# A change to a kernel

A Trainium2 kernel in raw Bass. Each change is traced through the code before it is run; then its result is given, and at the end why.

## The inputs

From the reference program:

~~~python
kernel_name = 'mk_audio_tower_d2_tok_audfeat1024_r4_413e8f'
~~~

The reference program's inputs, by name, type and shape:

~~~text
x: float32 [8, 128, 256]
L0_tok_W: float32 [256, 128]
L0_tok_b: float32 [256]
L0_attn_Wq: float32 [256, 256]
L0_attn_Wk: float32 [256, 256]
L0_attn_Wv: float32 [256, 256]
L0_attn_Wo: float32 [256, 256]
L0_attn_bo: float32 [256]
L0_ffn_gate_w: float32 [8, 256]
L0_ffn_gate_b: float32 [8]
L0_ffn_w1: float32 [8, 256, 1024]
L0_ffn_b1: float32 [8, 1024]
L0_ffn_w2: float32 [8, 1024, 256]
L0_ffn_b2: float32 [8, 256]
L1_attn_ln_gamma: float32 [256]
L1_attn_ln_beta: float32 [256]
L1_attn_Wq: float32 [256, 256]
L1_attn_bq: float32 [256]
L1_attn_Wk: float32 [256, 256]
L1_attn_bk: float32 [256]
L1_attn_Wv: float32 [256, 256]
L1_attn_bv: float32 [256]
L1_attn_Wo: float32 [256, 256]
L1_attn_bo: float32 [256]
L1_attn_mu: float32 [1, 1, 1, 1]
L1_ffn_weight: float32 [256, 256]
L1_ffn_bias: float32 [256]
~~~

## The kernel

This version passes the check below. Parts that the changes do not touch are left out, as marked.

~~~python
from contextlib import ExitStack
import concourse.bass as bass
from concourse import mybir
F32 = mybir.dt.float32
BF16 = mybir.dt.bfloat16
I32 = mybir.dt.int32
U32 = mybir.dt.uint32
U8 = mybir.dt.uint8
ALU = mybir.AluOpType
ACT = mybir.ActivationFunctionType
AX = mybir.AxisListType.X
P = 128
B, C_IN, T = 8, 128, 256
D, HEADS = 256, 16
DH = D // HEADS
# ... lines 16 to 19 left out
EXPERTS, HID = 8, 1024
HC = HID // P
TOPK = 2
PAIRS = HEADS // 2
# ... lines 24 to 37 left out
ROWS = SLOTS6 * DH
SHIFT_ROW = ROWS
# ... lines 40 to 45 left out
def stages(batch, first, last):
    return not isinstance(batch, int) or first <= batch <= last
# ... lines 48 to 54 left out
def tower_kernel(nc, a, out):
    with ExitStack() as ctx:
# ... lines 57 to 62 left out
        identb = sb("identb", [P, P], BF16)
        causal = sb("causal", [P, P], BF16)
# ... lines 65 to 79 left out
        before = sb("before", [P, P], BF16)
# ... lines 81 to 142 left out
        assert used[0] <= B2_BYTES + 4 * W2_BYTES
        used[0] = B2_BYTES + EARLY * W2_BYTES
        xin = carve([2, T], F32, 4)
        decay = carve([T], F32, 4)
        xs = carve([T], F32, 4)
        fw = carve([T], F32, 4)
        bw = carve([T], F32, 4)
        ew = carve([T], F32, 4)
        xh = carve([QT, D], F32, 4)
        x2h = carve([2, QT, D], F32, 4)
        xT = carve([DC, T], F32, 4)
        x2T = carve([DC, T], F32, 4)
        qkp = [carve([3, DC, T], BF16, 2) for _ in range(2)]
        qkr = [carve([DC, T], F32, 4) for _ in range(2)]
        stackq = carve([2, HEADS, T], BF16, 2)
        stackk = carve([2, HEADS, T], BF16, 2)
        vaug = carve([2, QT, HEADS, 32], F32, 4)
        mx = carve([HEADS, 3], F32, 4)
        mxn = carve([HEADS, 3], F32, 4)
        mneg = carve([QT, HEADS], BF16, 2)
        mT = carve([T], BF16, 2)
        probs = carve([PAIRS, 2, 3 * P], F32, 4)
        oa = carve([4, T], F32, 4)
        rr = carve([QT, HEADS], F32, 4)
        onat = carve([QT, D], F32, 4)
        oT = carve([DC, T], F32, 4)
        used[0] = B2_BYTES + EXPERTS * W2_BYTES
        w1b = carve([W1_BUFS, DC, HID], F32, 4)
        xt_in = carve([2, D], F32, 4)
        xtT = carve([2, DC, P], F32, 4)
        hidT = carve([2, HC, P], F32, 4)
        yt = carve([2, D], F32, 4)
        b1c = carve([2, HC], F32, 4)
        used[0] = 0
        first = carve([2, PAIRS, 2, 512], F32, 4)
        second = carve([4, 2, 512], F32, 4)
        stackq1 = carve([2, HEADS, T], BF16, 2)
        stackk1 = carve([2, HEADS, T], BF16, 2)
        n_y = w0T[:, 0:TOPK]
        n_xh = carve([QT, D], F32, 4)
        n_xT = carve([DC, T], F32, 4)
        n_qkp = [carve([3, DC, T], BF16, 2) for _ in range(2)]
        n_qkr = [carve([DC, T], F32, 4) for _ in range(2)]
        n_vaug = carve([2, QT, HEADS, 32], F32, 4)
        n_oa = carve([4, T], F32, 4)
        n_rr = carve([QT, HEADS], F32, 4)
        n_onat = carve([QT, D], F32, 4)
        n_oT = carve([DC, T], F32, 4)
        n_gate = carve([QT, TOPK], F32, 4)
        n_mom = carve([2, QT, 2], F32, 4)
        n_bst = carve([2, QT, 6], F32, 4)
        n_veps = carve([2, QT], F32, 4)
        n_rs = carve([2, QT], F32, 4)
        x3 = carve([TILES, D], F32, 4)
        amax = carve([2, QT], F32, 4)
        used[0] = 0
        w8 = carve([DC, D], F32, 4)
        amaxes = carve([2], F32, 4)
        amax_r = carve([2], F32, 4)
        scale_r = carve([4], F32, 4)
        scales = carve([4], F32, 4)
        f_y = carve([2, QT, D], F32, 4)
        f_e = carve([2, QT, D], I32, 4)
        f_t = carve([2, QT, D], F32, 4)
        f_q = carve([2, QT, D], BF16, 2)
        f_qT = carve([2, DC, T], BF16, 2)
        f_o = carve([2, QT, D], BF16, 2)
        f_out = carve([2, QT, D], F32, 4)
        psum = ctx.enter_context(nc.psum_tensor("psum", [P, 8, 512], F32))
        area = [psum[:, 0:2, :], psum[:, 2:4, :]]
        area3 = [*area, psum[:, 4:6, :]]
        pv_out = psum[:, 4:6, :].rearrange("p a (b t) -> p (a b) t", b=2)
        misc = [psum[:, 6, :], psum[:, 7, :]]
        turned = psum[:, 4:6, :]
        xg = nc.dram_tensor("xg", (EXPERTS * CAP, D), F32, kind="Internal").ap()
        yg = nc.dram_tensor("yg", (SLOTS, D), F32, kind="Internal").ap()
        names = """w_in settle consts ones_done wT_mm wT_done
# ... lines 220 to 226 stand in the diff
            ypos_done comb_done n_mv n_eps n_rstd n_stat n_xh n_xT_mm n_xT_done n_q_mm n_k_mm n_v_mm
            n_qh n_kh n_qr n_kr n_qm n_km n_ql n_kl n_v_done n_stkq n_stkk set_done
            s1_mm f1_done s2_mm f2_done prodD prodP n_pv n_oa n_ot1 n_rr n_on n_ot2 n_oT n_wo n_hbo n_h3
            m_stat m_mv m_eps m_rstd x3_done am_done
            q_step w8_in am_mm am_row sc_mm sc_done qz_y qz_q fT_mm fT_done f_mm f_o f_out""".split()
        scat = [sem(f"scat{u}") for u in range(2)]
        x_ld = [sem(f"x_ld{u}") for u in range(2)]
        w1_ld = [sem(f"w1_ld{n}") for n in range(W1_BUFS)]
        y_st = [sem(f"y_st{u}") for u in range(2)]
        o_out = [sem(f"o_out{u}") for u in range(2)]
        y_in = [sem(f"y_in{u}") for u in range(2)]
        S = {n: sem(n) for n in names}
        x_in = [sem(f"x_in{u}") for u in range(2)]
        LAST = B - 1
        def upto(eng, name, b, each=1):
            wait(eng, S[name], each * ((min(b, LAST) if isinstance(b, int) else b) + 1))
        def parity_count(k, u, d):
            return k + (u + d) // 2 + 1
        def dispatched(k, u, d):
            n = parity_count(k, u, d)
            return 16 + 16 * TOPK * QT * (max(n, 0) if isinstance(n, int) else n)
        def row(v):
            return v.rearrange("(o d) -> o d", o=1)
        def settled(eng):
            eng.sem_inc(S["settle"], 1)
        def batches(eng, iteration):
            for b in range(-2, 2):
                iteration(b, b % 2, b // 2)
            with eng.Fori(0, (B - 4) // 2) as it:
                for u in range(2):
                    iteration(it * 2 + (2 + u), u, it + 1)
            for b in range(B - 2, B + 2):
                iteration(b, b % 2, b // 2)
        def load_w1(sp, i):
            e = sp.value_load(tile_e[0:1, i:i + 1], min_val=0, max_val=EXPERTS - 1)
            sp.dma_start(w1b[:, i % W1_BUFS], a["L0_ffn_w1"][one(e), :, :].rearrange("o (c p) n -> p (o c) n", p=P)
                         ).then_inc(w1_ld[i % W1_BUFS], 16)
        TILE_E_STEP = 14
        with nc.Block() as block:
            @block.sync
            def _(sp):
                for i, name in enumerate(["L0_attn_Wq", "L0_attn_Wk", "L0_attn_Wv", "L0_attn_Wo", "L1_attn_Wq",
                                          "L1_attn_Wk", "L1_attn_Wv", "L1_attn_Wo"]):
                    sp.dma_start(wraw[:, i], a[name].rearrange("(j p) i -> p j i", p=P)).then_inc(S["w_in"], 16)
                sp.dma_start(wraw[:, 8, :, 0:C_IN],
                             a["L0_tok_W"].rearrange("(j p) i -> p j i", p=P)).then_inc(S["w_in"], 16)
                sp.dma_start(graw[0:EXPERTS, :], a["L0_ffn_gate_w"]).then_inc(S["w_in"], 16)
                sp.dma_start(b1raw[0:EXPERTS, :], a["L0_ffn_b1"]).then_inc(S["w_in"], 16)
                for dst, name in ((tok_b, "L0_tok_b"), (bo0, "L0_attn_bo"), (bv1, "L1_attn_bv"),
                                  (bo1, "L1_attn_bo"), (ffn_b, "L1_ffn_bias")):
                    sp.dma_start(dst[:], row(a[name]).to_broadcast(list(dst.shape))).then_inc(S["w_in"], 16)
                with nc.allow_non_contiguous_dma(reason="256 scalars each, one per partition"):
                    for i, name in enumerate(["L1_attn_ln_gamma", "L1_attn_ln_beta", "L1_attn_bq", "L1_attn_bk"]):
                        if i < 2:
                            sp.dma_start(cols[:, i, :], a[name].rearrange("(j p) -> p j", p=P)).then_inc(S["w_in"], 16)
                            continue
                        for j in range(DC):
                            sp.dma_start(cols[:, i, j:j + 1], a[name][j * P:(j + 1) * P].rearrange("(h d o) -> d h o", h=HALVES, o=1)
                                         ).then_inc(S["w_in"], 16)
                def load_w2(e):
                    sp.dma_start(w2s[:, e], a["L0_ffn_w2"][e].rearrange("(c p) n -> p c n", p=P)).then_inc(S["w_exp"], 16)
                def load_b2():
                    sp.dma_start(b2r, a["L0_ffn_b2"].rearrange("(o e) d -> o e d", o=1).to_broadcast([P, EXPERTS, D])
                                 ).then_inc(S["w_exp"], 16)
                def load_x(b, u, k):
                    wait(sp, S["scans_done"], 2 * (b - 1))
                    sp.dma_start(xin[:, u, :], a["x"][one(b), :, :].rearrange("o c t -> c (o t)")).then_inc(x_in[u], 16)
                def spread(b, u, part, which, done, landed):
                    sp.wait_ge(done, b + 1)
                    if part == 0 and which == 0:
                        settled(sp)
                        wait(sp, S["st_mm"], PAIRS * (b - 1))
                    stack = (stackq, stackk)[which]
                    for slot in (Q_SLOTS, K_SLOTS)[which][part]:
                        sp.dma_start(stack[DH * slot:DH * (slot + 1), u].rearrange("d h t -> d (h t)"),
                                     qkp[which][:, part].rearrange("p j t -> p (j t)")).then_inc(landed, 16)
                def iteration(b, u, k):
                    if stages(b + 2, 0, LAST):
                        load_x(b + 2, u, k + 1)
                    if isinstance(b, int) and b == 0:
                        load_w2(0)
                        load_w2(4)
                        load_w2(5)
                    if isinstance(b, int) and b == 1:
                        sp.wait_ge(S["wT_mm"], 11)
                        for e in range(1, 4):
                            load_w2(e)
                        load_b2()
                    if stages(b, 0, LAST):
                        sp.wait_ge(S["mT_done"], b + 1)
                        sp.dma_start(stackq[SHIFT_ROW:SHIFT_ROW + 1, u], mT[0:HEADS, :]).then_inc(S["mrow"], 16)
                    if stages(b + 1, 0, LAST):
                        v = 1 - u
                        spread(b + 1, v, 0, 0, S["qh_done"], S["stk_q"])
                        spread(b + 1, v, 0, 1, S["kh_done"], S["stk_k"])
                        spread(b + 1, v, 1, 0, S["qm_done"], S["stk_q"])
                        spread(b + 1, v, 1, 1, S["km_done"], S["stk_k"])
                        spread(b + 1, v, 2, 0, S["ql_done"], S["stk_q"])
                        spread(b + 1, v, 2, 1, S["kl_done"], S["stk_k"])
                batches(sp, iteration)
                sp.wait_ge(S["p_step"], TILE_E_STEP)
                load_w2(6)
                for i in range(W1_BUFS):
                    load_w1(sp, i)
                sp.wait_ge(S["set_done"], 1)
                for u in range(2):
                    sp.wait_ge(scat[u], 16 + 16 * TOPK * QT * B // 2)
                for e in range(EXPERTS):
                    n = sp.value_load(cnt[0:1, e:e + 1], min_val=0, max_val=TOKENS)
                    sp.dma_start(xg[bass.ds(n + e * CAP, P), :], zeros[:]).then_inc(S["zfill"], 16)
                sp.wait_ge(S["zfill"], 16 * EXPERTS)
            @block.gpsimd
            def _(pool):
                pool.dma_start(gate_b[:], row(a["L0_ffn_gate_b"]).to_broadcast([P, EXPERTS])).then_inc(scat[0], 16)
                pool.dma_start(neg_mu[:], a["L1_attn_mu"].rearrange("a b c d -> (a b) (c d)").to_broadcast([P, 1])
                               ).then_inc(scat[1], 16)
                pool.memset(zeros[:], 0.0).then_inc(S["set_done"], 1)
                pool.memset(ident[:], 0.0).then_inc(S["consts"], 1)
                pool.memset(identb[:], 0.0).then_inc(S["consts"], 1)
                pool.memset(causal[:], 0.0).then_inc(S["consts"], 1)
                pool.memset(half_exp[:], -0.5).then_inc(S["consts"], 1)
                pool.memset(before[:], 0.0).then_inc(S["consts"], 1)
                pool.memset(onesb[:], 1.0).then_inc(S["consts"], 1)
                pool.memset(ones_row[:], 1.0).then_inc(S["consts"], 1)
                pool.memset(ones8[:], 1.0).then_inc(S["consts"], 1)
                pool.memset(run[:], 0.0).then_inc(S["consts"], 1)
                pool.iota(iota8[:], pattern=[[1, EXPERTS]], base=0, channel_multiplier=0,
                          allow_small_or_imprecise_dtypes=True).then_inc(S["consts"], 1)
                pool.iota(iota_t[:], pattern=[[1, MOE_TILES]], base=0, channel_multiplier=0,
                          allow_small_or_imprecise_dtypes=True).then_inc(S["consts"], 1)
                pool.wait_ge(S["consts"], 11)
                pool.affine_select(out=before[:], in_=before[:], compare_op=ALU.is_ge, fill=1.0, base=0,
                                   pattern=[[-1, P]], channel_multiplier=1).then_inc(S["consts"], 1)
                for m in (ident, identb):
                    pool.affine_select(out=m[:], in_=m[:], compare_op=ALU.not_equal, fill=1.0, base=0,
                                       pattern=[[-1, P]], channel_multiplier=1).then_inc(S["consts"], 1)
                pool.affine_select(out=causal[:], in_=causal[:], compare_op=ALU.is_ge, fill=NEG, base=0,
                                   pattern=[[-1, P]], channel_multiplier=1).then_inc(S["consts"], 1)
                def norm_scale(b, n, got, s_eps, s_rstd):
                    pool.wait_ge(got, QT * (b + 1))
                    settled(pool)
                    pool.tensor_scalar(veps[:, n, :], mv[:, n, :, 1], LN_EPS, None, ALU.add).then_inc(s_eps, 1)
                    pool.wait_ge(s_eps, b + 1)
                    pool.tensor_tensor(rstd[:, n, :], veps[:, n, :], half_exp[:], ALU.pow).then_inc(s_rstd, 1)
                def iteration(b, u, k):
                    if stages(b - 1, 0, LAST):
                        pool.wait_ge(S["xh_done"], QT * b)
                        v = h[:, bass.ds((b - 1) * QT, QT), :]
                        pool.tensor_tensor(v, v, bo0[:].rearrange("p (o d) -> p o d", o=1).to_broadcast([P, QT, D]),
                                           ALU.add).then_inc(S["hbo_done"], 1)
                    if stages(b + 2, 0, LAST):
                        norm_scale(b + 2, 0, S["mv1"], S["veps1"], S["rstd1"])
                    if stages(b - 1, 0, LAST):
                        norm_scale(b - 1, 1, S["mv2"], S["veps2"], S["rstd2"])
                    if stages(b - 2, 0, LAST):
                        pool.wait_ge(S["xslot_done"], b)
                        settled(pool)
                        for c in range(TOPK):
                            for q in range(QT):
# ... lines 386 to 391 stand in the diff
                pool.dma_start(w2s[:, EXPERTS - 1], a["L0_ffn_w2"][EXPERTS - 1].rearrange("(c p) n -> p c n", p=P)
                               ).then_inc(S["w_late"], 16)
            @block.scalar
            def _(act):
                for n in range(8):
                    act.wait_ge(S["wT_mm"], n + 1)
                    src = misc[n % 2].rearrange("p (k o) -> p k o", o=P)
                    w = (w0T, w1T)[n // 4][:, n % 4].rearrange("p c (j o) -> p (c j) o", o=P)
                    if n % 4 < 2:
                        src = src.rearrange("p k (h d) -> p k d h", h=HALVES)
                        w = w.rearrange("p k (d h) -> p k d h", h=HALVES)
                    act.activation(w, src, ACT.Copy, scale=DH ** -0.5 if n % 4 == 0 else 1.0).then_inc(S["wT_done"], 1)
                act.wait_ge(S["wT_mm"], 9)
                act.activation(tok_wT[:], misc[0][:, 0:D], ACT.Copy, scale=0.5).then_inc(S["wT_done"], 1)
                act.wait_ge(S["wT_mm"], 10)
                act.copy(gate_wT[:].rearrange("p c e -> p (c e)"), misc[1][:, 0:DC * EXPERTS]).then_inc(S["wT_done"], 1)
                act.wait_ge(S["wT_mm"], 11)
                act.copy(b1T[:].rearrange("p c e -> p (c e)"), misc[0][:, 0:HC * EXPERTS]).then_inc(S["wT_done"], 1)
                act.mul(cols[:, 2, :], cols[:, 2, :], DH ** -0.5).then_inc(S["wT_done"], 1)
                act.wait_ge(scat[1], 16)
                act.mul(neg_mu[:], neg_mu[:], -1.0).then_inc(S["wT_done"], 1)
                def iteration(b, u, k):
                    v = 1 - u
                    if stages(b + 1, 0, LAST):
                        act.wait_ge(S["xT_mm"], b + 2)
                        wait(act, S["v_mm"], b + 1)
                        act.copy(xT.rearrange("p c t -> p (c t)"), misc[1]).then_inc(S["xT_done"], 1)
                    if stages(b - 2, 0, LAST):
                        act.wait_ge(S["xt2_mm"], b - 1)
                        act.copy(x2T.rearrange("p c t -> p (c t)"), misc[0]).then_inc(S["xt2_done"], 1)
                    if stages(b, 0, LAST):
                        act.wait_ge(S["mT_mm"], b + 1)
                        wait(act, S["mrow"], 16 * b)
                        act.copy(mT[0:HEADS, :], misc[0].bitcast(BF16)[0:HEADS, 0:T]).then_inc(S["mT_done"], 1)
                    if stages(b + 1, 0, LAST):
                        act.wait_ge(S["q_mm"], b + 2)
                        wait(act, S["stk_q"], 16 * SLOTS6 * (b + 1))
                        act.copy(qkp[0][:, 0].rearrange("p c t -> p (c t)"), misc[0]).then_inc(S["qh_done"], 1)
                        act.wait_ge(S["k_mm"], b + 2)
                        wait(act, S["stk_k"], 16 * SLOTS6 * (b + 1))
                        act.copy(qkp[1][:, 0].rearrange("p c t -> p (c t)"), misc[1]).then_inc(S["kh_done"], 1)
                    if stages(b - 2, 0, LAST):
                        act.wait_ge(S["gl_done"], b - 1)
                        act.activation(g_e[:], g_l[:], ACT.Exp).then_inc(S["ge_done"], 1)
                    if stages(b + 1, 0, LAST):
                        act.wait_ge(S["v_mm"], b + 2)
                        wait(act, S["pv_mm"], 4 * b)
                        act.copy(vaug[:, v, :, :, 0:DH],
                                 turned[:, 0, :].rearrange("p (q h d) -> p q h d", q=QT, h=HEADS)).then_inc(S["v_done"], 1)
                        act.wait_ge(S["qr_done"], b + 2)
                        act.copy(qkp[0][:, 1], qkr[0]).then_inc(S["qm_done"], 1)
                        act.wait_ge(S["kr_done"], b + 2)
                        act.copy(qkp[1][:, 1], qkr[1]).then_inc(S["km_done"], 1)
                    if stages(b - 1, 0, LAST):
                        act.wait_ge(S["ot2_mm"], b)
                        wait(act, S["wo_mm"], b - 1)
                        act.copy(oT.rearrange("p c t -> p (c t)"), turned[:, 1, :]).then_inc(S["oT_done"], 1)
                    for p in range(PAIRS):
                        if stages(b, 0, LAST):
                            act.wait_ge(S["st_mm"], PAIRS * b + p + 1)
                            wait(act, S["pv_mm"], 4 * (b - 1) + p // 2 + 1)
                            act.activation(probs[:, p], area[p % 2][:, :, 0:3 * P], ACT.Exp).then_inc(S["exp_done"], 1)
                    if stages(b, 0, LAST):
                        act.wait_ge(S["pv_mm"], 4 * (b + 1))
                        wait(act, S["ot1_mm"], b)
                        act.copy(oa, pv_out).then_inc(S["oa_done"], 1)
                batches(act, iteration)
            @block.vector
            def _(dve):
                dve.memset(decay, 1.0 - ALPHA).then_inc(S["ones_done"], 1)
                dve.memset(vaug[:, :, :, :, DH:32], 1.0).then_inc(S["ones_done"], 1)
                dve.memset(xslot[:], 0).then_inc(S["xslot_done"], 1)
                dve.memset(stackk[SHIFT_ROW:SHIFT_ROW + 1], 1.0).then_inc(S["ones_done"], 1)
                dve.wait_ge(S["ones_done"], 3)
                def split_rest(b, which, first, rest):
                    dve.wait_ge(first, b + 1)
                    dve.tensor_tensor(qkr[which], misc[which].rearrange("p (c t) -> p c t", c=DC), qkp[which][:, 0],
                                      ALU.subtract).then_inc(rest, 1)
# ... lines 470 to 472 left out
                def statistics(b, n, s_stat, s_mv):
                    settled(dve)
# ... lines 475 to 477 left out
                    settled(dve)
                    for q in range(QT):
                        dve.bn_aggr(mv[:, n, q, :], bst[:, n, q, :]).then_inc(s_mv, 1)
                def normalise(b, n, dst, s_rstd, s_out):
                    dve.wait_ge(s_rstd, b + 1)
                    for q in range(QT):
                        dve.tensor_scalar(dst(q), h[:, one(b * QT + q), :], mv[:, n, q, 0:1], rstd[:, n, q:q + 1],
# ... lines 485 to 487 left out
                def link(g, ins):
                    step[0] += 1
                    ins.then_inc(S["g_step"], 1)
                    dve.wait_ge(S["g_step"], g * GATE_STEPS + step[0])
                def gate_logits(g):
# ... lines 493 to 497 left out
                    ins = dve.tensor_tensor(g_l[:], misc[1][:, 0:QT * EXPERTS].rearrange("p (q e) -> p q e", q=QT),
                                            over(gate_b[:], 1, QE), ALU.add)
                    link(g, ins)
                    link(g, dve.tensor_reduce(g_m[:, 0, :], g_l[:], AX, ALU.max))
                    dve.tensor_tensor(g_l[:], g_l[:], over(g_m[:, 0, :], 2, QE), ALU.subtract).then_inc(S["gl_done"], 1)
                def choose_experts(g):
# ... lines 504 to 508 left out
                    settled(dve)
                    for q in range(QT):
                        ins = dve.max(top[:, q, :], g_p[:, q, :])
                    link(g, ins)
                    settled(dve)
                    for q in range(QT):
                        ins = dve.max_index(topi[:, q, :], top[:, q, :], g_p[:, q, :])
                    link(g, ins)
# ... lines 517 to 536 left out
                def iteration(b, u, k):
                    if stages(b, 0, LAST):
                        wait(dve, S["mneg_done"], 2 * b)
                        for p in range(PAIRS):
                            dve.wait_ge(S["sn_mm"], PAIRS * b + p + 1)
# ... lines 542 to 544 left out
                        dve.wait_ge(S["mx_done"], PAIRS * (b + 1))
# ... lines 546 to 565 left out
                    if stages(b - 1, 0, LAST):
                        dve.wait_ge(S["ot1_mm"], b)
                        wait(dve, S["ot2_mm"], b - 1)
                        wait(dve, S["on_done"], QT * (b - 1))
                        o1 = turned.rearrange("p q (h c) -> p q h c", c=32)
                        for q in range(QT):
                            dve.reciprocal(rr[:, q, :], o1[:, q, :, DH]).then_inc(S["rr_done"], 1)
                        for q in range(QT):
                            dve.wait_ge(S["rr_done"], QT * (b - 1) + q + 1)
                            dve.tensor_tensor(onat[:, q].rearrange("p (j h d) -> p h j d", j=DC, d=DH),
                                              o1[:, q, :, 0:DH].rearrange("p (h j) d -> p h j d", j=DC),
                                              rr[:, q, :].rearrange("p (h j o) -> p h j o", j=DC, o=1).to_broadcast([P, HALVES, DC, DH]),
                                              ALU.mult).then_inc(S["on_done"], 1)
# ... lines 579 to 599 left out
                    if stages(b - 1, 0, LAST):
                        dve.wait_ge(S["wo_mm"], b)
# ... lines 602 to 614 left out
                def chain(ins):
                    steps[0] += 1
                    ins.then_inc(S["p_step"], 1)
                    dve.wait_ge(S["p_step"], steps[0])
                tiles, end, start, base, offset = (pl[:, i, :] for i in range(1, 6))
# ... lines 620 to 625 left out
                chain(dve.tensor_scalar(base, start, float(P), None, ALU.mult))
                chain(dve.scalar_tensor_tensor(out=offset, in0=iota8[:], scalar=float(CAP), in1=base, op0=ALU.mult,
                                               op1=ALU.subtract))
                ME = [1, MOE_TILES, EXPERTS]
                chain(dve.tensor_tensor(owner[:], over(iota_t[:], 2, ME), over(start[0:1], 1, ME), ALU.is_ge))
# ... lines 631 to 634 left out
                chain(dve.tensor_copy(tile_e[:], tile_f[:]))
                assert steps[0] == TILE_E_STEP
                chain(dve.tensor_scalar(iota_t[:], iota_t[:], float(P), None, ALU.mult))
                chain(dve.tensor_tensor(owned[:], over(iota_t[:], 2, ME), over(offset[0:1], 1, ME), ALU.add))
                chain(dve.tensor_tensor(owned[:], owned[:], owner[:], ALU.mult))
                chain(dve.tensor_reduce(tile_f[:], owned[:], AX, ALU.add))
                chain(dve.tensor_copy(tile_row[:], tile_f[:]))
            @block.tensor
            def _(pe):
                pe.wait_ge(S["w_in"], 22 * 16)
                pe.wait_ge(S["consts"], 15)
                for n in range(8):
                    if n >= 2:
                        pe.wait_ge(S["wT_done"], n - 1)
                    for c in range(DC):
                        for j in range(DC):
                            mm = pe.transpose(misc[n % 2][:, c * D + j * P:c * D + (j + 1) * P],
                                              wraw[:, n, j, c * P:(c + 1) * P], ident[:])
                    mm.then_inc(S["wT_mm"], 1)
                pe.wait_ge(S["wT_done"], 7)
                for j in range(DC):
                    mm = pe.transpose(misc[0][:, j * P:(j + 1) * P], wraw[:, 8, j, 0:P], ident[:])
                mm.then_inc(S["wT_mm"], 1)
                pe.wait_ge(S["wT_done"], 8)
                for c in range(DC):
                    mm = pe.transpose(misc[1][:, c * EXPERTS:(c + 1) * EXPERTS], graw[0:EXPERTS, c * P:(c + 1) * P],
                                      ident[0:EXPERTS, 0:EXPERTS])
                mm.then_inc(S["wT_mm"], 1)
                pe.wait_ge(S["wT_done"], 9)
                for c in range(HC):
                    mm = pe.transpose(misc[0][:, c * EXPERTS:(c + 1) * EXPERTS], b1raw[0:EXPERTS, c * P:(c + 1) * P],
                                      ident[0:EXPERTS, 0:EXPERTS])
                mm.then_inc(S["wT_mm"], 1)
                pe.wait_ge(S["wT_done"], 13)
                pe.wait_ge(S["ones_done"], 3)
                def turn(bank, src, done):
                    for c in range(DC):
                        for q in range(QT):
                            mm = pe.transpose(bank[:, c * T + q * P:c * T + (q + 1) * P], src(q, c), ident[:])
                    mm.then_inc(done, 1)
                def project_rows(bank, w, done):
                    for j in range(DC):
                        for c in range(DC):
                            mm = pe.matmul(bank[:, j * T:(j + 1) * T], w0T[:, w, c, j * P:(j + 1) * P], xT[:, c, :],
                                           start=(c == 0), stop=(c == DC - 1))
                    mm.then_inc(done, 1)
                def project_tokens(bank, x, w, done):
                    for q in range(QT):
                        for c in range(DC):
                            mm = pe.matmul(bank[:, q * D:(q + 1) * D], x[:, c, q * P:(q + 1) * P], w(c),
                                           start=(c == 0), stop=(c == DC - 1))
                    mm.then_inc(done, 1)
                def scores_for_max(b, u):
                    pe.wait_ge(S["stk_q"], 16 * SLOTS6 * (b + 1))
                    pe.wait_ge(S["stk_k"], 16 * SLOTS6 * (b + 1))
                    for p in range(PAIRS):
                        if p < 2:
                            wait(pe, S["exp_done"], PAIRS * b - 1 + p)
                        elif p == 2:
                            wait(pe, S["oa_done"], b)
                        else:
                            pe.wait_ge(S["mx_done"], PAIRS * b + p - 2)
                        for i in range(2):
                            hd = 2 * p + i
                            dst = area3[p % 3][:, i, :]
                            pe.matmul(dst[:, 0:T], stackq[0:ROWS, u, hd, P:T], stackk[0:ROWS, u, hd, :],
                                      start=True, stop=False)
                            pe.matmul(dst[:, P:T], identb[:], causal[:], start=False, stop=True)
                            pe.matmul(dst[:, T:T + P], stackq[0:ROWS, u, hd, 0:P], stackk[0:ROWS, u, hd, 0:P],
                                      start=True, stop=False)
                            mm = pe.matmul(dst[:, T:T + P], identb[:], causal[:], start=False, stop=True)
                        mm.then_inc(S["sn_mm"], 1)
                def shifted_scores(b, u, p):
                    if p < 2:
                        pe.wait_ge(S["mx_done"], PAIRS * b + 7 + p)
                    else:
                        pe.wait_ge(S["exp_done"], PAIRS * b + p - 1)
                    for i in range(2):
# ... lines 713 to 726 stand in the diff
                    if g == 2:
                        wait(pe, S["oT_done"], b)
                    for kt in range(QT):
                        for i in range(4):
                            pr = probs[:, 2 * g + i // 2, i % 2]
                            dst = pv_out[32 * i:32 * i + 32, g]
                            mm = pe.matmul(dst if kt == 0 else dst[:, P:T], vaug[:, u, kt, head_of(4 * g + i), :],
                                           pr[:, 0:T] if kt == 0 else pr[:, T:T + P], start=(kt == 0), stop=(kt == 1))
                    mm.then_inc(S["pv_mm"], 1)
                def iteration(b, u, k):
                    if stages(b + 1, 0, LAST):
                        pe.wait_ge(S["xh_done"], QT * (b + 2))
                        wait(pe, S["h1_done"], b - 1)
                        turn(misc[1], lambda q, c: xh[:, q, c * P:(c + 1) * P], S["xT_mm"])
                    if stages(b, 0, LAST):
                        scores_for_max(b, u)
                    if stages(b - 2, 0, LAST):
                        pe.wait_ge(S["xn_done"], QT * (b - 1))
                        wait(pe, S["xslot_done"], b - 1)
                        upto(pe, "h0_done", b + 1)
                        turn(misc[0], lambda q, c: x2h[:, u, q, c * P:(c + 1) * P], S["xt2_mm"])
                    if stages(b - 1, 0, LAST):
                        pe.wait_ge(S["oa_done"], b)
                        if stages(b, 0, LAST):
                            pe.wait_ge(S["mx_done"], PAIRS * b + 6)
                        for q in range(QT):
                            for g in range(4):
                                mm = pe.transpose(turned[:, q, g * P:(g + 1) * P], oa[:, g, q * P:(q + 1) * P], ident[:])
                        mm.then_inc(S["ot1_mm"], 1)
                    if stages(b, 0, LAST):
                        pe.wait_ge(S["mneg_done"], 2 * (b + 1))
                        wait(pe, S["xt2_done"], b - 1)
                        for q in range(QT):
                            mm = pe.transpose(misc[0].bitcast(BF16)[0:HEADS, q * P:(q + 1) * P], mneg[:, q, :], identb[:])
                        mm.then_inc(S["mT_mm"], 1)
                    if stages(b - 2, 0, LAST):
                        pe.wait_ge(S["xt2_done"], b - 1)
                        upto(pe, "xT_done", b + 1)
                        for q in range(QT):
                            for c in range(DC):
                                mm = pe.matmul(misc[1][:, q * EXPERTS:(q + 1) * EXPERTS], x2T[:, c, q * P:(q + 1) * P],
                                               gate_wT[:, c, :], start=(c == 0), stop=(c == DC - 1))
                        mm.then_inc(S["lg_mm"], 1)
                    if stages(b + 1, 0, LAST):
                        pe.wait_ge(S["xT_done"], b + 2)
                        wait(pe, S["mT_done"], b + 1)
                        project_rows(misc[0], 0, S["q_mm"])
                        wait(pe, S["gl_done"], b - 1)
                        project_rows(misc[1], 1, S["k_mm"])
                        wait(pe, S["on_done"], QT * b)
                        project_tokens(turned[:, 0, :], xT, lambda c: w0T[:, 2, c, :], S["v_mm"])
                    if stages(b - 1, 0, LAST):
                        pe.wait_ge(S["on_done"], QT * b)
                        turn(turned[:, 1, :], lambda q, c: onat[:, q, c * P:(c + 1) * P], S["ot2_mm"])
                    if stages(b, 0, LAST):
                        pe.wait_ge(S["mrow"], 16 * (b + 1))
                        shifted_scores(b, u, 0)
                        shifted_scores(b, u, 1)
                    if stages(b + 2, 0, LAST):
                        pe.wait_ge(S["ew_done"], b + 3)
                        upto(pe, "qr_done", b + 1)
                        for q in range(QT):
                            mm = pe.matmul(misc[0][:, q * D:(q + 1) * D], ew[:, q * P:(q + 1) * P], tok_wT[:],
                                           start=True, stop=True)
                        mm.then_inc(S["tok_mm"], 1)
                    for g in range(4):
                        if g < 3 and stages(b, 0, LAST):
                            shifted_scores(b, u, 2 * g + 2)
                            shifted_scores(b, u, 2 * g + 3)
                        if g == 1 and stages(b - 1, 0, LAST):
                            pe.wait_ge(S["oT_done"], b)
                            upto(pe, "kr_done", b + 1)
                            project_tokens(misc[1], oT, lambda c: w0T[:, 3, c, :], S["wo_mm"])
                        if g == 3 and stages(b - 2, 0, LAST):
                            pe.wait_ge(S["hsum_done"], b - 1)
                            upto(pe, "h0_done", b + 2)
                            E = EXPERTS
                            pe.matmul(misc[0][:, 0:E], before[:], hsum[:, 0, :], start=True, stop=True)
# ... lines 805 to 817 left out
        with nc.Block() as block:
# ... lines 819 to 835 left out
            HALF = HC // 2
            @block.scalar
            def _(act):
                def iteration(i, u):
                    v = 1 - u
                    if has(i + 1):
# ... lines 842 to 844 left out
                        for c in range(HALF):
                            ins = act.activation(hidT[:, v, c, :], psum[:, 2 * v, c * P:(c + 1) * P], ACT.Relu,
                                                 bias=b1c[:, v, c:c + 1])
                        ins.then_inc(S["reluA"], 1)
# ... lines 849 to 854 left out
            def _(dve):
# ... lines 856 to 865 left out
                def iteration(i, u):
                    v = 1 - u
                    if has(i + 1):
# ... lines 869 to 874 left out
                        for c in range(HALF, HC):
                            ins = dve.tensor_scalar(hidT[:, v, c, :], psum[:, 2 * v + 1, (c - HALF) * P:(c - HALF + 1) * P],
                                                    b1c[:, v, c:c + 1], 0.0, ALU.add, ALU.max)
                        ins.then_inc(S["reluD"], 1)
# ... lines 879 to 923 left out
        def products_made(eng, b, p):
            if p < 0:
                b, p = b - 1, p + PAIRS
            if p in POOL_PAIRS:
                wait(eng, S["prodP"], len(POOL_PAIRS) * b + POOL_PAIRS.index(p) + 1)
            else:
                mine = [x for x in range(PAIRS) if x not in POOL_PAIRS]
                wait(eng, S["prodD"], len(mine) * b + mine.index(p) + 1)
        with nc.Block() as block:
            @block.sync
            def _(sp):
                def spread(b, u, part, which, done, landed):
                    sp.wait_ge(done, b + 1)
                    if part == 0 and which == 0:
                        settled(sp)
                        wait(sp, S["s2_mm"], PAIRS * (b - 1))
# ... lines 940 to 953 left out
            def _(pool):
                def norm_scale(b, n, got, s_eps, s_rstd):
                    pool.wait_ge(got, QT * (b + 1))
                    settled(pool)
# ... lines 958 to 961 left out
                def multiply(b, u, p):
                    pool.wait_ge(S["f2_done"], PAIRS * b + p + 1)
                    pool.tensor_tensor(first[:, u, p], first[:, u, p], second[:, p % 4], ALU.mult).then_inc(S["prodP"], 1)
                def iteration(b, u, k):
                    if stages(b + 2, 0, LAST):
                        pool.wait_ge(S["ypos_done"], 2 * (b + 3))
                        wait(pool, S["comb_done"], 4 * (b + 2))
                        settled(pool)
# ... lines 970 to 988 left out
            def _(act):
# ... lines 990 to 994 left out
                def iteration(b, u, k):
                    v = 1 - u
                    def pass1(p):
                        if stages(b, 0, LAST):
                            act.wait_ge(S["s1_mm"], PAIRS * b + p + 1)
                            function(first[:, u, p], area[p % 2], FIRST[u]).then_inc(S["f1_done"], 1)
                    def high(which, got, landed, done):
                        act.wait_ge(got, b + 2)
                        wait(act, landed, 16 * SLOTS6 * (b + 1))
                        for j in range(DC):
                            ins = act.activation(n_qkp[which][:, 0, j], misc[which][:, j * T:(j + 1) * T], ACT.Identity,
                                                 bias=cols[:, 2 + which, j:j + 1])
                        ins.then_inc(done, 1)
# ... lines 1008 to 1017 left out
                    if stages(b + 1, 0, LAST):
                        act.wait_ge(S["n_xT_mm"], b + 2)
                        wait(act, S["n_v_mm"], b + 1)
                        for c in range(DC):
                            ins = act.activation(n_xT[:, c], misc[1][:, c * T:(c + 1) * T], ACT.Identity,
                                                 scale=cols[:, 0, c:c + 1], bias=cols[:, 1, c:c + 1])
                        ins.then_inc(S["n_xT_done"], 1)
# ... lines 1025 to 1040 left out
                    if stages(b, 0, LAST):
                        for p in range(PAIRS):
                            act.wait_ge(S["s2_mm"], PAIRS * b + p + 1)
# ... lines 1044 to 1047 left out
            def _(dve):
                dve.memset(n_vaug[:, :, :, :, DH:32], 1.0).then_inc(S["set_done"], 1)
                dve.memset(amax[:, 1], 0.0).then_inc(S["set_done"], 1)
                def statistics(b, n, s_stat, s_mv):
                    settled(dve)
# ... lines 1053 to 1055 left out
                    settled(dve)
                    for q in range(QT):
                        dve.bn_aggr(n_mom[:, n, q, :], n_bst[:, n, q, :]).then_inc(s_mv, 1)
                def split_rest(b, which, got, rest):
                    dve.wait_ge(got, b + 1)
                    for j in range(DC):
                        ins = dve.scalar_tensor_tensor(out=n_qkr[which][:, j], in0=misc[which][:, j * T:(j + 1) * T],
                                                       scalar=cols[:, 2 + which, j:j + 1], in1=n_qkp[which][:, 0, j],
                                                       op0=ALU.add, op1=ALU.subtract)
                    ins.then_inc(rest, 1)
# ... lines 1066 to 1068 left out
                def multiply(b, u, p):
                    dve.wait_ge(S["f2_done"], PAIRS * b + p + 1)
                    dve.tensor_tensor(first[:, u, p], first[:, u, p], second[:, p % 4], ALU.mult).then_inc(S["prodD"], 1)
                def iteration(b, u, k):
# ... lines 1073 to 1129 left out
                    for p in range(PAIRS):
                        if p not in POOL_PAIRS and stages(b, 0, LAST):
                            multiply(b, u, p)
                    if stages(b - 1, 0, LAST):
# ... lines 1134 to 1140 left out
                        settled(dve)
# ... lines 1142 to 1147 left out
            def _(pe):
# ... lines 1149 to 1166 left out
                def scores(b, u, p, done):
                    for i in range(2):
                        hd = 2 * p + i
                        for kt in range(QT):
                            mm = pe.matmul(area[p % 2][:, i, kt * T:(kt + 1) * T],
                                           stackk1[0:ROWS, u, hd, kt * P:(kt + 1) * P], stackq1[0:ROWS, u, hd, :],
# ... lines 1173 to 1186 left out
                def iteration(b, u, k):
                    v = 1 - u
                    def pass1(p):
                        if stages(b, 0, LAST):
# ... lines 1191 to 1193 left out
                            if p < 2:
                                wait(pe, S["f2_done"], PAIRS * b - 1 + p)
                            else:
                                pe.wait_ge(S["f1_done"], PAIRS * b + p - 1)
# ... lines 1198 to 1236 left out
                    if stages(b, 0, LAST):
                        for p in range(PAIRS):
                            if p < 2:
                                pe.wait_ge(S["f1_done"], PAIRS * b + 7 + p)
                            else:
                                pe.wait_ge(S["f2_done"], PAIRS * b + p - 1)
# ... lines 1243 to 1248 left out
        with nc.Block() as block:
# ... lines 1250 to 1266 left out
            def _(act):
# ... lines 1268 to 1277 left out
                for n in range(B + 1):
# ... lines 1279 to 1283 left out
                    dst = fqT[:] if n == 0 else f_qT[:, n % 2]
                    act.copy(dst.rearrange("p c t -> p (c t)"), psum[:, 2 + n % 2, 0:T].bitcast(BF16)).then_inc(S["fT_done"], 1)
            @block.vector
            def _(dve):
                steps = [0]
                def chain(ins):
                    steps[0] += 1
                    ins.then_inc(S["q_step"], 1)
# ... lines 1292 to 1333 left out
            def _(pe):
# ... lines 1335 to 1341 left out
                for n in range(B + 1):
# ... lines 1343 to 1346 left out
                    for c in range(DC):
                        for q in range(QT):
                            mm = pe.transpose(psum[:, 2 + u, 0:T].bitcast(BF16)[:, c * T + q * P:c * T + (q + 1) * P],
                                              f_q[:, u, q, c * P:(c + 1) * P], identb[:])
# ... lines 1351 to 1380 left out
~~~

## The check

Each version is built for the chip and then run in the instruction-level simulator with its race detector on. The run must end, and the outputs must be finite and agree with the reference within bounds. A version can fail by a data race, a semaphore race, a deadlock, NaN or inf, wrong values, a read of memory that it has not written, or a refusal by the build. The simulator fills memory that was never written with NaN and refuses most reads of bytes that still belong to an earlier tile.

## Change 1, to the kernel above

~~~diff
--- before.py
+++ after.py
@@ -220,7 +220,7 @@
             xs_done scans_done ew_done tok_mm h0_done stat1 mv1 veps1 rstd1 xh_done xT_mm xT_done
             q_mm k_mm v_mm qh_done kh_done v_done qr_done kr_done qm_done km_done ql_done kl_done
             stk_q stk_k sn_mm mxn_done mx_done mneg_done mT_mm mT_done mrow
-            st_mm exp_done pv_mm oa_done ot1_mm rr_done on_done ot2_mm oT_done wo_mm
+            st_mm exp_done sel_done pv_mm oa_done ot1_mm rr_done on_done ot2_mm oT_done wo_mm
             hbo_done h1_done stat2 mv2 veps2 rstd2 xn_done xt2_mm xt2_done lg_mm gl_done ge_done g_step hsum_done rk_mm xslot_done
             w_exp p_step zfill w_late bias_done pos_step
             tx_mm xtT_done l1_lo l1_hi reluA reluD l2_mm y_ev
@@ -386,6 +386,14 @@
                                 pool.indirect_dma_start(
                                     out=xg, out_offset=bass.IndirectOffsetOnAxis(ap=xslot[:, c, q:q + 1], axis=0),
                                     in_=x2h[:, u, q, :], in_offset=None).then_inc(scat[u], 16)
+                    if stages(b, 0, LAST):
+                        for p in range(PAIRS):
+                            pool.wait_ge(S["exp_done"], PAIRS * b + p + 1)
+                            for n in (0, T):
+                                diagonal = probs[:, p, :, n:n + P]
+                                ins = pool.affine_select(out=diagonal, in_=diagonal, compare_op=ALU.is_ge, fill=0.0, base=0,
+                                                         pattern=[[0, 2], [1, P]], channel_multiplier=-1)
+                            ins.then_inc(S["sel_done"], 1)
                 batches(pool, iteration)
                 for u in range(2):
                     pool.wait_ge(scat[u], 16 + 16 * TOPK * QT * B // 2)
@@ -713,14 +721,12 @@
                         hd = 2 * p + i
                         dst = area[p % 2][:, i, :]
                         pe.matmul(dst[:, 0:T], stackk[0:ROWS + 1, u, hd, 0:P], stackq[0:ROWS + 1, u, hd, :],
-                                  start=True, stop=False)
-                        pe.matmul(dst[:, 0:P], causal[:], identb[:], start=False, stop=True)
-                        pe.matmul(dst[:, T:T + P], stackk[0:ROWS + 1, u, hd, P:T], stackq[0:ROWS + 1, u, hd, P:T],
-                                  start=True, stop=False)
-                        mm = pe.matmul(dst[:, T:T + P], causal[:], identb[:], start=False, stop=True)
+                                  start=True, stop=True)
+                        mm = pe.matmul(dst[:, T:T + P], stackk[0:ROWS + 1, u, hd, P:T], stackq[0:ROWS + 1, u, hd, P:T],
+                                       start=True, stop=True)
                     mm.then_inc(S["st_mm"], 1)
                 def weigh_values(b, u, g):
-                    pe.wait_ge(S["exp_done"], PAIRS * b + 2 * g + 2)
+                    pe.wait_ge(S["sel_done"], PAIRS * b + 2 * g + 2)
                     if g == 0:
                         upto(pe, "v_done", b + 1)
                         wait(pe, S["on_done"], QT * b)
~~~

### Trace

1. The diff, hunk by hunk.
 - Names: adds semaphore `sel_done`.
 - Pool `iteration`: at its end, for batch b and each of 8 pairs, waits `exp_done`, runs two `affine_select` in place on `probs[:, p, :, n:n + P]` (n = 0 and n = T = 256), and increments `sel_done` on the second.
 - PE `shifted_scores`: drops the two causal matmuls into `area[p % 2]` (banks 0-1 or 2-3). Each remaining matmul is `start=True, stop=True`.
 - PE `weigh_values`: the wait on `exp_done` >= 8b+2g+2 becomes `sel_done` >= 8b+2g+2.

2. Is the new mask the same one? `causal` is built from `pattern=[[-1, P]], channel_multiplier=1`, so causal[p, j] = NEG for j > p. As the stationary operand against `identb` it gave out[k, q] = causal[q, k], which is NEG for k > q. The new select keeps -k + q >= 0 and writes 0.0 for k > q. Columns 0:128 hold keys 0-127 against queries 0-127, and 256:384 hold keys 128-255 against queries 128-255. Columns 128:256 were never masked. The pattern `[[0, 2], [1, P]]` fits the [128, 2, 128] view. The masks agree.

3. Can the unmasked exp do harm? The shift row comes from the masked maximum, so a masked-out entry may now have a positive argument. A very large one would overflow in `probs`, before the select could replace it with 0.0. The printed lines do not bound the scores. The concern is likely small.

4. Are the operands legal? `probs` is carved with F32 in SBUF. GpSimd cannot touch PSUM, and this access does not. The same engine already runs `affine_select` on SBUF. PSUM flags: `dst[:, 0:T]` and `dst[:, T:T + P]` are disjoint columns of one bank, each written by one `start` matmul. No accumulation is left there to lose its bits.

5. Ordering on `probs`. ScalarE writes pair p, Pool waits `exp_done` >= 8b+p+1, and PE waits `sel_done`. Only the n = T select increments. Each Q7 core finishes its share of one instruction before starting the next, and completion needs all eight cores, as the Trainium skill's GPSIMD engine page describes. The n = 0 writes therefore precede the increment. The next batch's exp waits `pv_mm` >= 4(b-1)+p//2+1, which PE reaches only after `sel_done`. The rewrite is ordered.

6. Waits lost with the change: PE's `exp_done` wait is implied by `sel_done`. `shifted_scores` keeps its own waits on `exp_done` and `mx_done` before reusing `area`. That leaves progress: can Pool always reach its selects?

7. Pool's order in iteration b is: `hbo` for b-1; `norm_scale(b + 2, 0, ...)`; `norm_scale(b - 1, 1, S["mv2"], ...)`, waiting `mv2` >= 2b; the scatter for b-2, waiting `xslot_done` >= b; then the selects for b. Pool's queue is in order, so a blocked wait holds the selects.

8. First trips. At b = -2 and b = -1 `stages(b, 0, LAST)` is false, so no select runs. At b = 0 neither `stages(b - 1, ...)` nor `stages(b - 2, ...)` holds. Pool does `norm_scale(2, 0)`, whose tokens come from `tok_mm`. PE issues that in iteration 0 before its g loop, after shifted pairs 0 and 1, which `weigh_values` does not gate. Pool then selects pairs 0-7 as exp completes. `shifted_scores` for p >= 2 needs only `exp_done`. `sel_done` reaches 8 and batch 0 can finish.

9. b = 1. Pool does `hbo` and `norm_scale(3, 0)`, then `norm_scale(0, 1)`, which waits `mv2` >= 2. Who raises `mv2` for batch 0? It is the variance of the row after the attention residual, in `mv[:, 1]`. VectorE reaches it in the part of its iteration 1 that opens with `if stages(b - 1, 0, LAST): dve.wait_ge(S["wo_mm"], b)`, that is `wo_mm` >= 1. The body of that block is left out, but these statistics need the output projection of batch 0.

10. Who raises `wo_mm` to 1? PE in iteration 1, inside `for g in range(4)`: `if g == 1 and stages(b - 1, 0, LAST)` ... `project_tokens(misc[1], oT, ..., S["wo_mm"])`. What precedes it on PE? At g = 0 come shifted pairs 2 and 3. The call of `weigh_values` lies in left-out lines 805 to 817. The printed structure fits a call at the foot of the g body: the loop runs to g = 3 while scores are issued only for `g < 3`, two pairs ahead, and `weigh_values(b, u, g)` needs exactly pairs 2g and 2g+1.

11. With that call, PE at b = 1, g = 0 waits `sel_done` >= 8·1+0+2 = 10. Pool has given 8 and gives the next two only after `norm_scale(0, 1)`. That needs `mv2` >= 2, which needs `wo_mm` >= 1, which PE issues at g = 1, behind its wait for 10. Before the change PE waited there on `exp_done` >= 10, which ScalarE supplies without Pool. The circle is PE → Pool → VectorE → PE.

12. Could another engine break it? ScalarE only supplies exp for pairs 0-3 and then waits on `st_mm` from the held PE. SP does not signal any of these three semaphores. Nothing printed breaks it.

13. A second circle of the same kind, at b = 2: Pool's scatter waits `xslot_done` >= 2. The memset gives 1 and batch 0's expert choice gives the next. Its name list runs `hsum_done rk_mm xslot_done`, and the rank matmul is issued by PE at `g == 3` of iteration 2, behind weighing steps that wait for `sel_done` >= 18 and above. Pool's selects for b = 2 stand after that scatter. Middle trips repeat both circles. At the last batch, b = 7, both still apply.

14. Weighing. Mask, columns, operand rules and the `probs` ordering all hold. The fault is the place of the selects at the end of Pool's iteration, behind waits whose producers PE reaches only after those selects. It is met in iteration 1 on every schedule, because each queue involved is in order. The one reservation is that the call of `weigh_values` is unseen; if it stood after the whole g loop, the circle would open. The forecast is a deadlock.

Verdict before the run: it deadlocks (chance of passing: 7 in 100).

### Result

The version deadlocked.

~~~text
DeadlockException: Deadlock detected!
simulate(): machine quiescent with 5 timeline(s) still parked — deadlock:
  Core 0: DVE waits for PE, PE waits for PL, PL waits for DVE.
  The program has branches, so an instruction said to be still to come may never run.
  Core 0: DVE is stuck at I-1436 (EventSemaphore, just before kernel.py:612): wo_mm (Sem162) is 0 and must be >= 1. PE I-2724 (Matmult, kernel.py:692) would add 1, but comes 21 instructions after I-2700, where PE is stuck; 5 more instructions would add to it.
  Core 0: PE is stuck at I-2700 (EventSemaphore, just before kernel.py:739): sel_done (Sem154) is 8 and must be >= 10. PL I-511 (TensorScalarAffineSelect, kernel.py:394) would add 1, but comes 4 instructions after I-505, where PL is stuck; 39 more instructions would add to it.
  Core 0: PL is stuck at I-505 (EventSemaphore, just before kernel.py:368): mv2 (Sem166) is 0 and must be >= 2. DVE I-1444 (BNStatsAggregate, kernel.py:488) would add 1, but comes 6 instructions after I-1436, where DVE is stuck; 11 more instructions would add to it.
  Core 0: SP is stuck at I-170 (DMACopy, kernel.py:317): mT_done (Sem150) is 2 and must be >= 3. ACT I-984 (TensorCopy, kernel.py:433) would add 1, but comes 18 instructions after I-946, where ACT is stuck; 3 more instructions would add to it.
  Core 0: ACT is stuck at I-946 (EventSemaphore, just before kernel.py:461): st_mm (Sem152) is 12 and must be >= 13. PE I-2713 (Matmult, kernel.py:725) would add 1, but comes 12 instructions after I-2700, where PE is stuck; 35 more instructions would add to it.
~~~

## Trying a fix

Steps 9 to 11 found it: DVE holds on `wo_mm` >= 1, PE on `sel_done` 8 of 10, PL on `mv2` 0 of 2. The selects must precede `norm_scale(b - 1, 1, ...)` and, by step 13, the scatter; after `norm_scale(b + 2, 0, ...)` they keep `rstd1` early.

~~~diff
--- before.py
+++ after.py
@@ -377,4 +377,12 @@
                     if stages(b + 2, 0, LAST):
                         norm_scale(b + 2, 0, S["mv1"], S["veps1"], S["rstd1"])
+                    if stages(b, 0, LAST):
+                        for p in range(PAIRS):
+                            pool.wait_ge(S["exp_done"], PAIRS * b + p + 1)
+                            for n in (0, T):
+                                diagonal = probs[:, p, :, n:n + P]
+                                ins = pool.affine_select(out=diagonal, in_=diagonal, compare_op=ALU.is_ge, fill=0.0, base=0,
+                                                         pattern=[[0, 2], [1, P]], channel_multiplier=-1)
+                            ins.then_inc(S["sel_done"], 1)
                     if stages(b - 1, 0, LAST):
                         norm_scale(b - 1, 1, S["mv2"], S["veps2"], S["rstd2"])
@@ -387,12 +395,4 @@
                                     out=xg, out_offset=bass.IndirectOffsetOnAxis(ap=xslot[:, c, q:q + 1], axis=0),
                                     in_=x2h[:, u, q, :], in_offset=None).then_inc(scat[u], 16)
-                    if stages(b, 0, LAST):
-                        for p in range(PAIRS):
-                            pool.wait_ge(S["exp_done"], PAIRS * b + p + 1)
-                            for n in (0, T):
-                                diagonal = probs[:, p, :, n:n + P]
-                                ins = pool.affine_select(out=diagonal, in_=diagonal, compare_op=ALU.is_ge, fill=0.0, base=0,
-                                                         pattern=[[0, 2], [1, P]], channel_multiplier=-1)
-                            ins.then_inc(S["sel_done"], 1)
                 batches(pool, iteration)
                 for u in range(2):
~~~

The selects now need `exp_done` and the earlier `norm_scale(b + 2, 0, ...)`. In the failed run Pool had passed that call for batch 3 while DVE still waited on `wo_mm`, so it does not need the weighing. PE can reach `wo_mm` and the rank matmul. The left-out DVE order might put a rank wait before `mv1` from b = 2, and an overflow or race could have been hidden; both look unlikely. Chance of passing: 85 in 100.

The patched version passed the check.

The pass confirms that this place opens the circle; the patched version was not run on a chip. "The selects must precede" is too wide: before the `mv2` wait PE needs only pairs 0 and 1, for `weigh_values` at g = 0. The patch cures the fault and keeps the change, but the second `norm_scale` now also waits for pairs 2-7. Splitting the loop there, with the remaining selects still before the scatter, would free it. The forecast's doubt about DVE rested on left-out lines.

## Why change 1 failed

The rule comes from the code and the message: an in-order queue cannot pass a blocked wait, so a gate must not stand behind a wait whose producer sits behind that gate, directly or through another engine. Before the change `exp_done`, from ACT, released PE without Pool.

A chip would very likely hang too (not run): the Trainium skill's PSUM page makes GpSimd's and VectorE's queues strict FIFO, and matmuls start in program order, so no schedule breaks the circle.

The trace in hindsight. Steps 9 to 11 decided it, and the message bears them out.

Step 10 rested on left-out lines for the call of `weigh_values`; PE stuck on `sel_done` before the `wo_mm` matmul settles that. Step 9 likewise assumed the body behind the `wo_mm` wait; I-1444 after I-1436 confirms it. Step 12's ACT claim fits: `st_mm` 12 is pairs 0-3 of batch 1.

Step 13's second circle, through `xslot_done`, rested partly on semaphore names and was never reached. The patched version does not have it, since all selects precede the scatter. The stalled run did not test steps 3 and 5 in full; the patched version's pass shows no overflow harm on these inputs and no race on `probs`.

To carry over. When work that gates one engine moves to another engine's in-order queue, list every wait ahead of it there and check whether any producer of those waits sits behind the new gate, directly or through another engine's waits. Count this from the first iteration where the new gate and such a wait meet: here iteration 1, before the stages for b - 2 are active.
